# A change to a kernel

A Trainium2 kernel in raw Bass. Each change is traced through the code before it is run; then its result is given, and at the end why.

## The inputs

From the reference program:

~~~python
kernel_name = 'mk_seq_postln_d4_jaxref_r8_c793d2'
~~~

The reference program's inputs, by name, type and shape:

~~~text
L0_attn_x: float32 [8, 256, 128]
L0_attn_Wq: float32 [128, 128]
L0_attn_bq: float32 [128]
L0_attn_Wk: float32 [128, 128]
L0_attn_bk: float32 [128]
L0_attn_Wv: float32 [128, 128]
L0_attn_bv: float32 [128]
L0_attn_Wp: float32 [128, 128]
L0_attn_bp: float32 [128]
L0_ffn_w1: float32 [128, 512]
L0_ffn_b1: float32 [512]
L0_ffn_w2: float32 [512, 128]
L0_ffn_b2: float32 [128]
L1_attn_W_q: float32 [1024, 128]
L1_attn_W_k: float32 [1024, 128]
L1_attn_W_v: float32 [1024, 128]
L1_attn_W_o: float32 [128, 1024]
L1_ffn_gate_w: float32 [8, 128]
L1_ffn_w1: float32 [8, 128, 448]
L1_ffn_w2: float32 [8, 448, 128]
L1_ffn_w3: float32 [8, 128, 448]
L2_attn_Win: float32 [128, 128]
L2_attn_bin_: float32 [128]
L2_attn_A_log: float32 [128, 64]
L2_attn_B: float32 [128, 64]
L2_attn_C: float32 [128, 64]
L2_attn_Dp: float32 [128]
L2_attn_dt: float32 [128]
L2_attn_Wout: float32 [128, 128]
L2_attn_bout: float32 [128]
L2_ffn_weight: float32 [128, 128]
L2_ffn_ln_gamma: float32 [128]
L2_ffn_ln_beta: float32 [128]
L3_attn_W_in: float32 [644, 128]
L3_attn_conv_w: float32 [384, 1, 4]
L3_attn_conv_b: float32 [384]
L3_attn_dt_bias: float32 [4]
L3_attn_A_log: float32 [4]
L3_attn_D: float32 [4]
L3_attn_norm_w: float32 [256]
L3_attn_W_out: float32 [128, 256]
L3_ffn_W_r: float32 [128, 128]
L3_ffn_W_k: float32 [128, 128]
L3_ffn_W_v: float32 [128, 128]
L3_ffn_mu_r: float32 [128]
L3_ffn_mu_k: float32 [128]
~~~

## The kernel

This version passes the check below. Parts that the changes do not touch are left out, as marked.

~~~python
from contextlib import ExitStack
import numpy as np
import concourse.bass as bass
from concourse import mybir
ALU = mybir.AluOpType
ACT = mybir.ActivationFunctionType
AX = mybir.AxisListType
F32 = mybir.dt.float32
BF16 = mybir.dt.bfloat16
P = 128
BATCH = 8
SEQ = 256
NTOK = BATCH * SEQ
NT = NTOK // P
NC = 4
CT = NT // NC
# ... lines 17 to 27 left out
D_INNER, N_HEADS3, HEAD3 = 256, 4, 64
# ... lines 29 to 36 left out
def build(nc, I, fwd_dram, inv_dram, out, levels=LEVELS):
    with ExitStack() as ctx:
        def sb(name, shape, dt=F32):
            return ctx.enter_context(nc.sbuf_tensor(name, shape, dt))
        def sem(name):
            return ctx.enter_context(nc.semaphore(name))
        ps = ctx.enter_context(nc.psum_tensor("ps", [P, 8, BANK], F32))
        x_tok = sb("x_tok", [P, NT, P])
        xT = sb("xT", [P, NTOK])
        wT = sb("wT", [P, 3084])
        ident = sb("ident", [P, P])
        ones = sb("ones", [P, P])
        tri = sb("tri", [P, P])
        below = sb("below", [P, P])
# ... lines 51 to 61 left out
        cols = sb("cols", [P, 40])
        A = sb("arena_a", [P, 20900])
        B = sb("arena_b", [P, 21700])
        def carve(arena, at, *dims):
            n = int(np.prod(dims))
            v = arena[:, at:at + n]
            if len(dims) == 1:
                return v
            names = ["a", "b", "c", "d"][:len(dims)]
            return v.rearrange(f"p ({' '.join(names)}) -> p {' '.join(names)}",
# ... lines 72 to 78 stand in the diff
        s_w1 = sem("weights_l1_loaded")
        s_wr = sem("weights_rest_loaded")
        s_kw = sem("ssm_parameters_loaded")
        s_four = sem("fourier_loaded")
        s_cols = sem("columns_loaded")
        s_const = sem("constants_ready")
        N_CONST = 10
        N_COLS = 12
        s_pool = sem("pool_chain")
        s_dve = sem("dve_chain")
# ... lines 89 to 95 stand in the diff
        s_tp = sem("x_transposed_in_psum")
        s_xT = sem("xT_ready")
        s_wtp = sem("weights_transposed")
        s_wev = sem("weights_T_ready")
        w1s = carve(A, 10112, FFN0)
        w2s = carve(A, 10624, 4, P)
# ... lines 102 to 112 left out
        wgroups = [
# ... lines 114 to 117 left out
            ([w3in_nat[:, k, :] for k in range(4)], W3IN, s_wr, 16 * N_WR),
            ([w3in_nat[:, 4, :], w3dt_nat[0:N_HEADS3, :]], W3IN + 512, s_wr, 16 * N_WR),
# ... lines 120 to 124 left out
        x_in = I["L0_attn_x"].rearrange("b (t p) c -> p (b t) c", p=P)
        x_out = out.rearrange("b (t p) c -> p (b t) c", p=P)
# ... lines 127 to 260 left out
        xc = carve(B, 0, 3, NTOK)
        cT = carve(B, 6144, NTOK)
        xs = carve(B, 8192, NT, N_HEADS3, HEAD3)
# ... lines 264 to 267 left out
        (d_v, d_n, d_l, d_dt, d_a) = (carve(B, 20560 + 64 * k, NT, N_HEADS3) for k in range(5))
        ssv = carve(B, 21020, NT)
        rms = carve(B, 21040, NT)
        hd = carve(B, 21060, 3, N_HEADS3)
        dsk = carve(B, 21072, N_HEADS3)
        sqj = carve(B, 21080, 2, D_INNER)
        sz = carve(A, 6144, NT, D_INNER)
        xdd = carve(A, 10240, 2, 2, N_HEADS3, HEAD3)
        lmat = carve(A, 14400, 2, 2, N_HEADS3, P)
        xraw = carve(A, 0, 3, NTOK)
        state = carve(A, 16448, 2, D_INNER)
        b_tok = carve(A, 16960, 2, NSTATE)
        xend = carve(A, 17088, 2, N_HEADS3, HEAD3)
        yst = carve(A, 17600, 2, N_HEADS3, HEAD3)
        dexp = carve(A, 18112, 2, BATCH, N_HEADS3)
        s_hd = sem("ssd_head_constants_loaded")
        s_cum = sem("ssd_tile_decays_in_psum")
        s_dexp = sem("ssd_tile_decays_ready")
# ... lines 286 to 291 left out
        s_dtp = sem("ssd_dt_in_psum")
        s_sp1 = sem("ssd_minus_abs_ready")
        s_ea = sem("ssd_exp_alog")
        s_sp2 = sem("ssd_log_ready")
        s_a = sem("ssd_decay_ready")
        s_z = sem("ssd_z_in_psum")
        s_sz = sem("ssd_silu_z_ready")
        s_xbc = sem("ssd_xbc_in_psum")
# ... lines 300 to 332 left out
        s_rp = sem("mix_r_in_psum")
        s_rs = sem("mix_sigmoid_ready")
        s_ew = [sem(f"moe_weights_loaded_{r}") for r in range(2)]
        BURST = (2, 4, 5, 7)
        def normalised(layer, c):
# ... lines 338 to 350 stand in the diff
                    for k, n in enumerate(["bq", "bk", "bv"]):
                        sp.dma_start(bqkv[:, P * k:P * (k + 1)], I["L0_attn_" + n].partition_broadcast(P)).then_inc(s_b0, 16)
                    sp.dma_start(bias_tok[:, 0, :], I["L0_attn_bp"].partition_broadcast(P)).then_inc(s_b0, 16)
            sp.dma_start(w1s[:], I["L0_ffn_w1"]).then_inc(s_wf, 16)
            sp.dma_start(w2s[:], I["L0_ffn_w2"].rearrange("(j p) e -> p j e", p=P)).then_inc(s_wf, 16)
            sp.dma_start(b1c[:], I["L0_ffn_b1"].rearrange("(j p) -> p j", p=P),
                         allow_slow_non_contiguous=True).then_inc(s_wf, 16)
            sp.dma_start(bias_tok[:, 1, :], I["L0_ffn_b2"].partition_broadcast(P)).then_inc(s_wf, 16)
            for k, n in enumerate(["W_q", "W_k", "W_v"]):
                sp.dma_start(l1w[:, k, :, :], I["L1_attn_" + n].rearrange("(j p) c -> p j c", p=P)).then_inc(s_w1, 16)
            sp.dma_start(l1wo, I["L1_attn_W_o"]).then_inc(s_w1, 16)
            for dst, src in [(gate_nat[0:EXPERTS, :], I["L1_ffn_gate_w"]), (win_nat, I["L2_attn_Win"]),
                             (wout_nat, I["L2_attn_Wout"]),
                             (w3in_nat, I["L3_attn_W_in"][0:640, :].rearrange("(k p) c -> p k c", p=P)),
                             (w3dt_nat[0:N_HEADS3, :], I["L3_attn_W_in"][640:644, :]),
                             (w3out_nat, I["L3_attn_W_out"]), (wrkv_nat[:, 0, :], I["L3_ffn_W_r"]),
                             (wrkv_nat[:, 1, :], I["L3_ffn_W_k"]), (wrkv_nat[:, 2, :], I["L3_ffn_W_v"])]:
                sp.dma_start(dst, src).then_inc(s_wr, 16)
            for dst, src in [(kA, I["L2_attn_A_log"]), (kB, I["L2_attn_B"]), (kC, I["L2_attn_C"]),
                             (cols[:, 0:1], I["L2_attn_dt"].rearrange("(p a) -> p a", a=1)),
                             (dpr[0:1, :], I["L2_attn_Dp"].rearrange("(a c) -> a c", a=1))]:
                sp.dma_start(dst, src).then_inc(s_kw, 16)
            sp.dma_start(bias_tok[:, 2, :], I["L2_attn_bout"].partition_broadcast(P)).then_inc(s_four, 16)
            sp.dma_start(four, fwd_dram.rearrange("(k p) f -> p k f", p=P)).then_inc(s_four, 16)
            sp.dma_start(finv, inv_dram.rearrange("(k p) t -> p k t", p=P)).then_inc(s_four, 16)
            for dst, src in [(bin_tok, I["L2_attn_bin_"].partition_broadcast(P)), (bw, I["L2_ffn_weight"]),
                             (hd[:, 0, :], I["L3_attn_A_log"].partition_broadcast(P)),
                             (hd[:, 1, :], I["L3_attn_dt_bias"].partition_broadcast(P)),
                             (dsk, I["L3_attn_D"].partition_broadcast(P))]:
                sp.dma_start(dst, src).then_inc(s_hd, 16)
            for col, name in [(1, "L2_ffn_ln_gamma"), (2, "L2_ffn_ln_beta"), (22, "L3_ffn_mu_r"), (23, "L3_ffn_mu_k")]:
                sp.dma_start(cols[:, col:col + 1], I[name].rearrange("(p a) -> p a", a=1)).then_inc(s_cols, 16)
            for k in range(3):
                sp.dma_start(cols[:, 3 + k:4 + k], I["L3_attn_conv_b"][P * k:P * (k + 1)].rearrange("(p a) -> p a", a=1)
                             ).then_inc(s_cols, 16)
                sp.dma_start(cols[:, 6 + 4 * k:10 + 4 * k],
                             I["L3_attn_conv_w"][P * k:P * (k + 1)].rearrange("p a j -> p (a j)")).then_inc(s_cols, 16)
            for k in range(2):
                sp.dma_start(cols[:, 20 + k:21 + k], I["L3_attn_norm_w"][P * k:P * (k + 1)].rearrange("(p a) -> p a", a=1)
                             ).then_inc(s_cols, 16)
            if levels > 3:
                for e in range(EXPERTS):
                    if e == 0:
                        sp.wait_ge(s_out, 2 * NC)
                        sp.wait_ge(s_ab, 8)
                    if e >= 2:
                        sp.wait_ge(s_eop, 2 * (e - 1))
                    sp.dma_start(ew1[e % 2], I["L1_ffn_w1"][e]).then_inc(s_ew[e % 2], 16)
                    sp.dma_start(ew3[e % 2], I["L1_ffn_w3"][e]).then_inc(s_ew[e % 2], 16)
# ... lines 400 to 407 stand in the diff
            n = [0]
            def link(ins):
                n[0] += 1
                ins.then_inc(s_pool, 1)
                pool.wait_ge(s_pool, n[0])
# ... lines 413 to 429 left out
            link(g.memset(tri[:], 1.0))
            g.affine_select(out=tri[:], in_=tri[:], compare_op=ALU.is_ge, fill=0.0, base=0,
# ... lines 432 to 438 left out
            link(g.memset(below[:], 1.0))
            g.affine_select(out=below[:], in_=below[:], compare_op=ALU.is_gt, fill=0.0, base=0,
# ... lines 441 to 443 left out
            def add_bias(level, c, slot):
                pool.wait_ge(s_tp, NC * level + c + 1)
                xc = x_tok[:, CT * c:CT * (c + 1), :]
                g.tensor_tensor(xc, xc, bias_tok[:, slot, :].unsqueeze(1).broadcast_to([P, CT, P]),
                                ALU.add).then_inc(s_xb, 1)
            def normaliser(stats, scale, offset, c, eps):
                t = slice(CT * c, CT * (c + 1))
                g.tensor_scalar(offset[:, t], stats[:, t, 0], -1.0, None, ALU.mult)
                link(g.tensor_scalar(scale[:, t], stats[:, t, 1], eps, None, ALU.add))
# ... lines 453 to 464 left out
            for s in range(BATCH + 8):
                if s < BATCH:
# ... lines 467 to 470 left out
                    g.tensor_tensor(qk, qk, gmax[:, t, :].unsqueeze(3).broadcast_to([P, 2, 32, HDIM0]),
                                    ALU.subtract).then_inc(s_qsub, 1)
                if 1 <= s <= BATCH:
# ... lines 474 to 477 left out
                    g.tensor_tensor(qk, qk, grec[:, t, :].unsqueeze(3).broadcast_to([P, 2, 32, HDIM0]),
                                    ALU.mult).then_inc(s_qk, 1)
                if 4 <= s < BATCH + 4:
# ... lines 481 to 483 left out
                    g.tensor_tensor(o0[:, t, :], o0[:, t, :], qkv[:, t, 0:P], ALU.add).then_inc(s_o0, 1)
# ... lines 485 to 488 left out
            if levels > 1:
# ... lines 490 to 493 left out
                for c in range(NC):
# ... lines 495 to 498 left out
                    g.tensor_tensor(kexp[:, q, :], iota_l[:].unsqueeze(1).broadcast_to([P, 16, P]),
                                    ka2[:, q].unsqueeze(2).broadcast_to([P, 16, P]), ALU.mult).then_inc(s_kprod, 1)
# ... lines 501 to 505 left out
            if levels > 3:
                for t in range(NT):
# ... lines 508 to 510 left out
                    g.tensor_tensor(comb[:, t % 4].rearrange("p (e s) -> p e s", s=CAP), disp[:, t % 4],
                                    r_pr[:, t, :].unsqueeze(2).broadcast_to([P, EXPERTS, CAP]),
# ... lines 513 to 515 left out
            if levels > 4:
# ... lines 517 to 519 left out
                for hb in range(2):
                    bs = slice(4 * hb, 4 * hb + 4)
                    for k, op in enumerate([ALU.subtract, ALU.add]):
# ... lines 523 to 533 left out
            if levels > 6:
                def decay_matrices(b):
                    if b >= 2:
                        pool.wait_ge(s_lp, 2 * (b - 1))
                    g.tensor_tensor(lmat[:, b % 2], below[:].unsqueeze(1).unsqueeze(1).broadcast_to([P, 2, N_HEADS3, P]),
                                    d_a[:, 2 * b:2 * b + 2, :].unsqueeze(3).broadcast_to([P, 2, N_HEADS3, P]),
                                    ALU.mult).then_inc(s_lm, 1)
                pool.wait_ge(s_a, 1)
# ... lines 542 to 544 left out
                def decayed_x(b):
# ... lines 546 to 548 left out
                    g.tensor_tensor(xend[:, b % 2], xs[:, 2 * b, :, :],
                                    dexp[:, 0, b, :].unsqueeze(2).broadcast_to([P, N_HEADS3, HEAD3]),
                                    ALU.mult).then_inc(s_xe, 1)
                pool.wait_ge(s_dexp, 1)
                decayed_x(0)
                for b in range(BATCH):
# ... lines 555 to 559 left out
                    g.tensor_tensor(second, second, yst[:, b % 2], ALU.add).then_inc(s_yd2, 1)
# ... lines 561 to 563 left out
                    pool.wait_ge(s_sz, 2 * NC)
                    g.tensor_tensor(ygt[:, b % 2], ygt[:, b % 2], sz[:, 2 * b:2 * b + 2, :], ALU.mult).then_inc(s_yg, 1)
# ... lines 566 to 572 left out
            if levels > 7:
                for c in range(NC):
                    b = slice(2 * c, 2 * c + 2)
                    pool.wait_ge(s_xT, 7 * NC + c + 1)
# ... lines 577 to 582 left out
        def _(act):
            a = nc.scalar
            def weights_out(k):
# ... lines 586 to 588 left out
                a.activation(wT[:, col:col + w], ps[:, weights_bank(k), 0:w], ACT.Copy).then_inc(s_wev, 1)
            def pair_of_banks(bank):
                return ps[:, bank:bank + 2, :].rearrange("p k c -> p (k c)")[:, 0:ST * P]
            def xT_out(level, c):
                act.wait_ge(s_tp, NC * level + c + 1)
                a.activation(xT[:, CHUNK * c:CHUNK * (c + 1)], ps[:, c, :], ACT.Copy).then_inc(s_xT, 1)
            def normalise(dst, scale, offset, c, signal):
                last = c == NC - 1
                for i in range(CT * c, CT * (c + 1) - (2 if last else 0)):
                    ins = a.activation(dst[:, i, :], x_tok[:, i, :], ACT.Identity, bias=offset[:, i:i + 1],
                                       scale=scale[:, i:i + 1])
                ins.then_inc(signal, 1 if last else 2)
            def ln_apply(layer, c):
# ... lines 602 to 610 stand in the diff
                    a.activation(e, e, ACT.Exp).then_inc(s_qexp, 1)
                if 2 <= s < BATCH + 2:
                    b = s - 2
                    act.wait_ge(s_qtp, b + 1)
                    a.activation(q0T[:, 256 * b:256 * (b + 1)], ps[:, 7, 0:256], ACT.Copy).then_inc(s_q0T, 1)
                if 5 <= s < BATCH + 5:
                    b = s - 5
                    act.wait_ge(s_otp, b + 1)
                    a.activation(o0T[:, 256 * b:256 * (b + 1)], ps[:, 2, 0:256], ACT.Copy).then_inc(s_o0T, 1)
                if s == BATCH:
                    act.wait_ge(s_kw, 16 * 5)
                    a.activation(kE, kA, ACT.Exp, scale=-1.0).then_inc(s_ke, 1)
# ... lines 623 to 626 left out
            for k in range(4):
                act.wait_ge(s_ab, k + 1)
                a.activation(l1A[:, 4 * k:4 * k + 4, :], ps[:, 4 + k, :].rearrange("p (h c) -> p h c", c=P),
                             ACT.Copy).then_inc(s_abs, 1)
            if levels > 1:
                for c in range(NC):
                    xT_out(1, c)
                    if c >= 2:
                        act.wait_ge(s_out, NC + c - 1)
                    for j in range(4):
                        act.wait_ge(s_h0, 4 * c + j + 1)
                        a.activation(h0T[:, c % 2, j, :], ps[:, 4 + j, :], ACT.Gelu,
                                     bias=b1c[:, j:j + 1]).then_inc(s_g0, 1)
                for k in range(4):
                    act.wait_ge(s_ab, 4 + k + 1)
                    a.activation(l1B[:, 4 * k:4 * k + 4, :], ps[:, 4 + k, :].rearrange("p (h c) -> p h c", c=P),
                                 ACT.Copy).then_inc(s_abs, 1)
            if levels > 2:
                for c in range(NC):
                    xT_out(2, c)
                for k in range(2):
                    act.wait_ge(s_g, k + 1)
                    a.activation(gram[:, 4 * k:4 * k + 4, :], ps[:, 4 + k, :].rearrange("p (h c) -> p h c", c=P),
                                 ACT.Copy).then_inc(s_gs, 1)
                for g in range(BATCH // GB + 1):
                    if g < BATCH // GB:
                        for b in range(GB):
                            for j in (0, 2):
# ... lines 655 to 657 left out
                                a.activation(gbuf[:, g % 2, 4 * j:4 * j + 4, P * b:P * (b + 1)],
                                             ps[:, 4 + j, :].rearrange("p (h c) -> p h c", c=P),
                                             ACT.Copy).then_inc(s_gba, 1)
                            if g == 1 and b == 0:
                                act.wait_ge(s_kaw, 2)
                                a.activation(kg2, ka2, ACT.Exp, scale=float(P)).then_inc(s_kg, 1)
                            if g in (1, 2):
# ... lines 665 to 667 left out
                                a.activation(kexp[:, q, :], kexp[:, q, :], ACT.Exp).then_inc(s_kexp, 1)
                    if g >= 1:
                        q = g - 1
                        act.wait_ge(s_m, q + 1)
                        a.activation(l1M[:, GB * q:GB * (q + 1), :],
                                     ps[:, q % 4, 0:GB * P].rearrange("p (b c) -> p b c", c=P),
                                     ACT.Copy, scale=float(HDIM1) ** -0.5).then_inc(s_ms, 1)
                for c in range(NC):
                    ln_apply(2, c)
                    if levels > 3 and c:
                        xT_out(3, c - 1)
            if levels > 3:
                xT_out(3, NC - 1)
                act.wait_ge(s_lsub, 1)
                a.activation(r_pr, r_lg, ACT.Exp).then_inc(s_lexp, 1)
                def combT_out(t):
                    act.wait_ge(s_ctp, t + 1)
                    a.activation(combT[:, t, :], pair_of_banks(2 * (t % 2)), ACT.Copy).then_inc(s_cT, 1)
                for b in range(BATCH):
                    act.wait_ge(s_xdp, 2 * b + 1)
                    a.activation(xd[:, 0:4, b, :], ps[:, 4 + 2 * (b % 2), 0:HALF_SLOTS].rearrange("p (e s) -> p e s", s=CAP),
                                 ACT.Copy).then_inc(s_xda, 1)
                    if b == 0:
                        act.wait_ge(s_kfp, 1)
                        a.activation(kf, ps[:, 6, :].rearrange("p (m c) -> p m c", c=P), ACT.Copy).then_inc(s_kf, 1)
# ... lines 693 to 695 left out
                def outT(e):
                    for hb in range(2):
                        act.wait_ge(s_eop, 2 * e + hb + 1)
                        a.activation(eoT[:, 4 * hb:4 * hb + 4, e, :],
                                     ps[:, 2 * (e % 2) + hb, 0:HALF_SLOTS].rearrange("p (b s) -> p b s", s=CAP),
                                     ACT.Copy).then_inc(s_eoT, 1)
                for n in range(EXPERTS * 2 * NFB):
# ... lines 703 to 706 left out
                    a.activation(esil[0:FB, n % 2, :], ps[0:FB, 4 + n % 2, 0:HALF_SLOTS], ACT.Silu).then_inc(s_sil, 1)
# ... lines 708 to 713 left out
                for b in range(BATCH):
                    act.wait_ge(s_eot, b + 1)
                    a.activation(eo[:, b].rearrange("p k c -> p (k c)"), pair_of_banks(4 + 2 * (b % 2)),
                                 ACT.Copy).then_inc(s_eo, 1)
            if levels > 4:
                for c in range(NC):
                    xT_out(4, c)
                for c in range(NC):
                    act.wait_ge(s_y, c + 1)
                    a.activation(yT[:, CHUNK * c:CHUNK * (c + 1)], ps[:, c, :], ACT.Copy).then_inc(s_yT, 1)
                for c in range(NC):
                    ln_apply(4, c)
            if levels > 5:
# ... lines 727 to 730 left out
                for c in range(NC):
                    act.wait_ge(s_tp, NC * 5 + c + 1)
                    a.activation(xnT[:, CHUNK * c:CHUNK * (c + 1)], ps[:, c, :], ACT.Identity,
                                 bias=cols[:, 2:3], scale=cols[:, 1:2]).then_inc(s_xT, 1)
                for c in range(NC):
                    ln_apply(5, c)
            if levels > 6:
                act.wait_ge(s_hd, 80)
# ... lines 739 to 748 stand in the diff
                        act.wait_ge(s_conv, 3 * c + k + 1)
                        a.activation(xc[:, k, t], xc[:, k, t], ACT.Silu).then_inc(s_xc, 1)
                    act.wait_ge(s_conv, 3 * c + 3)
                    a.activation(xc[0:NSTATE, 2, t], xc[0:NSTATE, 2, t], ACT.Silu).then_inc(s_xc, 1)
                    a.activation(cT[0:NSTATE, t], xc[NSTATE:P, 2, t], ACT.Silu).then_inc(s_xc, 1)
                for c in range(NC):
                    t = slice(CHUNK * c, CHUNK * (c + 1))
# ... lines 756 to 774 stand in the diff
                        act.wait_ge(s_sq, b)
                    for i in range(2):
                        t = 2 * b + i
                        ins = a.activation(sqj[:, i], ygt[:, b % 2, i, :], ACT.Square, accum_out=ssv[:, t:t + 1])
                    ins.then_inc(s_sq, 1)
                def yT_out(b):
                    act.wait_ge(s_yt, b + 1)
                    a.activation(ygT[:, :, SEQ * b:SEQ * (b + 1)], ps[:, 3, :].rearrange("p (k t) -> p k t", k=2),
                                 ACT.Copy).then_inc(s_ygT, 1)
                def decays_out(p):
# ... lines 785 to 787 left out
                    a.activation(mring[:, p % 3], ps[:, 4 + p % 2, :].rearrange("p (h k t) -> p h k t", h=2, k=2),
                                 ACT.Exp).then_inc(s_le, 1)
                decays_out(0)
                decays_out(1)
                for p in range(2 * BATCH):
                    b, half = divmod(p, 2)
                    if half == 0:
                        act.wait_ge(s_stp, b + 1)
                        a.activation(state[0:NSTATE, b % 2], ps[0:NSTATE, 6, 0:D_INNER], ACT.Copy).then_inc(s_st, 1)
                    if p + 2 < 2 * BATCH:
                        decays_out(p + 2)
                    if half == 0 and b in (2, 4):
                        convolved(b // 2 + 1)
# ... lines 801 to 807 left out
            if levels > 7:
                for c in range(NC):
                    act.wait_ge(s_tp, NC * 7 + c + 1)
                    a.activation(xpad[:, 2 * c:2 * c + 2, 1:SEQ + 1], ps[:, c, :].rearrange("p (b t) -> p b t", b=2),
                                 ACT.Copy).then_inc(s_xT, 1)
# ... lines 813 to 821 left out
        def _(dve):
            v = nc.vector
            n = [0]
            def link(ins):
                n[0] += 1
                ins.then_inc(s_dve, 1)
                dve.wait_ge(s_dve, n[0])
            def ln_stats(layer, c, bias_count=None):
# ... lines 830 to 834 left out
                xc_tok = x_tok[:, t, :]
                if layer == 5:
                    link(v.scalar_tensor_tensor(out=xc_tok, in0=out, scalar=cols[:, 38:39], in1=xc_tok,
                                                op0=ALU.mult, op1=ALU.add))
                elif layer == 6:
                    dve.wait_ge(s_rms, c + 1)
                    for i in range(CT):
                        k = CT * c + i
                        ins = v.scalar_tensor_tensor(out=x_tok[:, k, :], in0=out[:, i, :], scalar=rms[:, k:k + 1],
                                                     in1=x_tok[:, k, :], op0=ALU.mult, op1=ALU.add)
                    link(ins)
                elif layer == 7:
                    dve.wait_ge(s_rs, c + 1)
                    link(v.tensor_tensor(gate_r[:, t, :], out, gate_r[:, t, :], ALU.mult))
                    link(v.tensor_tensor(xc_tok, gate_r[:, t, :], xc_tok, ALU.add))
                else:
                    link(v.tensor_tensor(xc_tok, out, xc_tok, ALU.add))
                for i in range(CT * c, CT * (c + 1)):
                    ins = v.bn_stats(bn[:, i, :], x_tok[:, i, :])
# ... lines 854 to 857 left out
            def normalise(dst, stats, scale, tiles):
                for i in tiles:
                    ins = v.tensor_scalar(dst[:, i, :], x_tok[:, i, :], stats[:, i, 0:1], scale[:, i:i + 1],
                                          ALU.subtract, ALU.mult)
                return ins
            def ln_apply(layer, c):
                dve.wait_ge(s_rstd, NC * layer + c + 1)
                normalise(x_tok, mv, rstd, range(CT * c, CT * (c + 1))).then_inc(s_xtok, 2)
            def layer_norm(layer, bias_from=None):
# ... lines 867 to 870 left out
                if layer in BURST:
                    dve.wait_ge(s_rstd, NC * layer + NC)
                    normalise(x_tok, mv, rstd, (NT - 2, NT - 1)).then_inc(s_xtok, 1)
# ... lines 874 to 948 left out
            if levels > 3:
# ... lines 950 to 964 left out
                link(v.scalar_tensor_tensor(out=r_p2, in0=r_oh, scalar=-2.0, in1=r_pr, op0=ALU.mult, op1=ALU.add))
# ... lines 966 to 970 left out
                v.tensor_tensor(r_mask, r_oh, r_s, ALU.add).then_inc(s_mask, 1)
                dve.wait_ge(s_mask, 1)
                dve.wait_ge(s_cnt, 1)
                pair = lambda x: x.rearrange("p (b two) e -> p b two e", two=2)
                v.tensor_tensor(pair(r_pos), ps[:, 5, 0:NT * EXPERTS].rearrange("p (two b e) -> p b two e", two=2, e=EXPERTS),
                                pair(r_mask), ALU.mult).then_inc(s_pos, 1)
                def dispatch(t):
# ... lines 978 to 980 left out
                    v.tensor_tensor(disp[:, t % 4], iota_slot[:].unsqueeze(1).broadcast_to([P, EXPERTS, CAP]),
                                    r_pos[:, t, :].unsqueeze(2).broadcast_to([P, EXPERTS, CAP]),
# ... lines 983 to 989 left out
                v.tensor_tensor(ktok[0:1, 0, :], ktok[0:1, 0, :], dpr[0:1, :], ALU.add).then_inc(s_kt, 1)
# ... lines 991 to 1007 left out
            if levels > 4:
                dve.wait_ge(s_hd, 80)
                def u_out(c):
                    dve.wait_ge(s_u, c + 1)
                    v.tensor_tensor(u_tok[:, CT * c:CT * (c + 1), :], ps[:, c, :].rearrange("p (t c) -> p t c", c=P),
                                    bin_tok.unsqueeze(1).broadcast_to([P, CT, P]), ALU.add).then_inc(s_us, 1)
                for c in range(3):
                    u_out(c)
                for hb in range(2):
                    for k, (um, km) in enumerate([(0, 0), (0, 2), (2, 2), (2, 0)]):
                        dve.wait_ge(s_uf, 2 * hb + k // 2 + 1)
                        dve.wait_ge(s_kf, 1)
                        v.tensor_tensor(prod[:, 4 * hb + k], ps[:, 4 + um:6 + um, :].rearrange("p m (b c) -> p m b c", c=P),
                                        kf[:, km:km + 2, :].unsqueeze(2).broadcast_to([P, 2, 4, P]),
# ... lines 1022 to 1025 left out
            if levels > 5:
                for c in range(NC):
                    dve.wait_ge(s_xtok, normalised(4, c))
                    for i in range(CT * c, CT * (c + 1)):
                        ins = v.bn_stats(bn[:, i, :], x_tok[:, i, :])
# ... lines 1031 to 1036 left out
                v.tensor_reduce(cols[:, 24:25], bw, AX.X, ALU.add, apply_absolute_value=True)
                for c in range(NC):
                    dve.wait_ge(s_xT, 5 * NC + c + 1)
                    ins = v.tensor_reduce(cols[:, 25 + c:26 + c], xnT[:, CHUNK * c:CHUNK * (c + 1)], AX.X, ALU.max,
                                          apply_absolute_value=True)
                link(ins)
                v.tensor_reduce(cols[:, 29:30], cols[:, 25:29], AX.X, ALU.max).then_inc(s_gmx, 1)
                dve.wait_ge(s_gt, 1)
                v.tensor_reduce(cols[0:1, 36:37], ps[0:1, 4, 0:P], AX.X, ALU.max).then_inc(s_gm1, 1)
                dve.wait_ge(s_gb2, 1)
                gam, beta, thr, nthr = cols[:, 30:31], cols[:, 34:35], cols[:, 35:36], cols[:, 37:38]
                link(v.tensor_copy(cols[:, 30:32], ps[:, 5, 0:2]))
                v.reciprocal(cols[:, 32:33], gam)
                link(v.tensor_scalar(beta, cols[:, 31:32], 1.0 / (P * P), None, ALU.mult))
                v.tensor_scalar(cols[:, 33:34], cols[:, 32:33], 128.0, None, ALU.mult)
                v.tensor_scalar(cols[:, 38:39], gam, beta, 1.0 / 128.0, ALU.mult, ALU.mult)
                link(v.tensor_scalar(thr, beta, 1e-5, 0.5, ALU.add, ALU.mult))
# ... lines 1054 to 1057 left out
                for c in range(NC):
                    t = slice(CHUNK * c, CHUNK * (c + 1))
                    link(v.tensor_scalar(xqT[:, t], xnT[:, t], cols[:, 33:34], QCLIP, ALU.mult, ALU.min))
                    v.tensor_scalar(xqT[:, t], xqT[:, t], -QCLIP, None, ALU.max).then_inc(s_xq, 1)
                layer_norm(5)
            if levels > 6:
                for k in range(2):
# ... lines 1065 to 1079 stand in the diff
                    acc = xc[:, k, CHUNK * c:CHUNK * (c + 1)].rearrange("p (b t) -> p b t", b=2)
                    for j in range(1, 4):
                        ins = v.scalar_tensor_tensor(out=acc[:, :, j:SEQ], in0=src[:, :, 0:SEQ - j],
                                                     scalar=cols[:, 9 + 4 * k - j:10 + 4 * k - j],
                                                     in1=acc[:, :, j:SEQ], op0=ALU.mult, op1=ALU.add)
# ... lines 1085 to 1093 stand in the diff
                        dve.wait_ge(s_yd, b - 1)
                    t = slice(2 * b, 2 * b + 2)
                    src = ps[:, 2, :].rearrange("p (t h e) -> p t h e", t=2, h=N_HEADS3)
                    v.tensor_tensor(xs[:, t, :, :], src, d_dt[:, t, :].unsqueeze(3).broadcast_to([P, 2, N_HEADS3, HEAD3]),
                                    ALU.mult)
                    v.tensor_tensor(xdd[:, b % 2], src,
                                    dsk.unsqueeze(1).unsqueeze(3).broadcast_to([P, 2, N_HEADS3, HEAD3]),
                                    ALU.mult).then_inc(s_xs, 1)
                def scores_out(b):
                    dve.wait_ge(s_gtp, b + 1)
                    v.tensor_tensor(gts[:, b % 2], ps[:, 6, 0:256].rearrange("p (k t) -> p k t", k=2),
                                    tri[:].unsqueeze(1).broadcast_to([P, 2, P]), ALU.mult)
                    v.tensor_copy(b_tok[:, b % 2], ps[:, 6, 256:256 + NSTATE]).then_inc(s_gts, 1)
                def state_y_out(b):
# ... lines 1108 to 1110 left out
                    v.tensor_tensor(yst[:, b % 2], ps[:, 6, 0:D_INNER].rearrange("p (h e) -> p h e", e=HEAD3),
                                    dexp[:, 1, b, :].unsqueeze(2).broadcast_to([P, N_HEADS3, HEAD3]),
                                    ALU.mult).then_inc(s_yi, 1)
                def add_d(b):
# ... lines 1115 to 1119 left out
                    v.tensor_tensor(ygt[:, b % 2], ps[:, ssd_bank(b), :].rearrange("p (t c) -> p t c", t=2),
                                    xdd[:, b % 2].rearrange("p t h e -> p t (h e)"), ALU.add).then_inc(s_yd, 1)
                def mean_square(c):
                    dve.wait_ge(s_sq, 2 * c + 2)
                    t = slice(CT * c, CT * (c + 1))
                    v.tensor_scalar(ssv[:, t], ssv[:, t], 1.0 / D_INNER, 1e-5, ALU.mult, ALU.add).then_inc(s_ssv, 1)
                xs_out(0)
                scores_out(0)
                dve.wait_ge(s_dexp, 1)
                for p in range(2 * BATCH):
# ... lines 1130 to 1132 left out
                    v.tensor_tensor(mring[:, p % 3], mring[:, p % 3], gts[:, b % 2].unsqueeze(1).broadcast_to([P, 2, 2, P]),
# ... lines 1134 to 1148 left out
                    if 1 <= p < 7:
                        taps(2 + (p - 1) // 3, (p - 1) % 3)
# ... lines 1151 to 1156 left out
            if levels > 7:
                for c in range(NC):
                    b = slice(2 * c, 2 * c + 2)
                    dve.wait_ge(s_dif, c + 1)
                    v.scalar_tensor_tensor(out=xk[:, b, :], in0=xdif[:, b, :], scalar=cols[:, 23:24],
                                           in1=xpad[:, b, 0:SEQ], op0=ALU.mult, op1=ALU.add).then_inc(s_xk, 1)
                    v.scalar_tensor_tensor(out=xr[:, b, :], in0=xdif[:, b, :], scalar=cols[:, 22:23],
                                           in1=xpad[:, b, 0:SEQ], op0=ALU.mult, op1=ALU.add).then_inc(s_xr, 1)
# ... lines 1165 to 1169 left out
        def _(pe):
# ... lines 1171 to 1182 left out
                    at += r
                mm.then_inc(s_wtp, 1)
            def x_transpose(level, c):
                if level == 5:
                    pe.wait_ge(s_xh, 2 * (c + 1))
# ... lines 1188 to 1194 stand in the diff
                mm.then_inc(s_tp, 1)
            def xTt(t):
                return xT[:, P * t:P * (t + 1)]
            def half_rows(k):
# ... lines 1199 to 1206 stand in the diff
                    b = s
                    pe.wait_ge(s_xT, b // 2 + 1)
                    if s == 0:
                        pe.wait_ge(s_wev, 1)
                    else:
                        pe.wait_ge(s_qevac, b)
                    for i in range(2):
# ... lines 1214 to 1219 stand in the diff
                    if b >= 1:
                        pe.wait_ge(s_ctxs, b)
                    for i in range(2):
                        t = 2 * b + i
                        mm = te.matmul(ps[:, 6, 0:144], qkv[:, t, P:2 * P], qkv[:, t, 256:400],
# ... lines 1225 to 1231 left out
                if 3 <= s < BATCH + 3:
# ... lines 1233 to 1237 left out
                    else:
                        pe.wait_ge(s_xT, NC)
# ... lines 1240 to 1255 left out
                for c in {7: [0], 9: [1], 13: [2, 3]}.get(s, []):
                    pe.wait_ge(s_o0T, 2 * c + 2 if c < 2 else BATCH)
                    pe.wait_ge(s_onum, 2 * c + 2)
                    for i in range(CT):
                        t = CT * c + i
                        mm = te.matmul(ps[:, c, P * i:P * (i + 1)], o0T[:, P * t:P * (t + 1)], wT[:, WP:WP + P],
# ... lines 1262 to 1277 left out
            if levels > 1:
                pe.wait_ge(s_wf, 64)
                def hidden0(c):
                    x_transpose(1, c)
                    pe.wait_ge(s_xT, NC + c + 1)
# ... lines 1283 to 1303 left out
                for k in range(4):
                    r = half_rows(k)
                    for i in range(4):
                        pair = 4 * (k % 2) + i
                        mm = te.matmul(ps[:, 4 + k, P * i:P * (i + 1)], l1w[r, 2, pair, :],
                                       wT[r, WO1 + P * pair:WO1 + P * (pair + 1)], start=True, stop=True)
                    mm.then_inc(s_ab, 1)
            if levels > 2:
                for c in range(NC):
                    x_transpose(2, c)
                    if c % 2 == 0:
                        pe.wait_ge(s_abs, 8)
                    for b in (2 * c, 2 * c + 1):
                        for i in range(2):
                            mm = te.matmul(ps[:, 4 + b // 4, P * (b % 4):P * (b % 4 + 1)], x_tok[:, 2 * b + i, :],
# ... lines 1319 to 1322 left out
                def sum_heads(g):
                    pe.wait_ge(s_gba, 2 * GB * (g + 1))
                    pe.wait_ge(s_gbv, 2 * GB * (g + 1))
                    pe.wait_ge(s_xT, 2 * NC + g + 1)
# ... lines 1327 to 1346 left out
            if levels > 3:
# ... lines 1348 to 1368 left out
                for t in range(NT):
                    pe.wait_ge(s_xT, 3 * NC + t // CT + 1)
# ... lines 1371 to 1462 left out
            if levels > 4:
                upair = u_tok.rearrange("p (b two) c -> p b two c", two=2)
                def u_in(c):
                    pe.wait_ge(s_xT, 4 * NC + c + 1)
                    for i in range(CT):
                        mm = te.matmul(ps[:, c, P * i:P * (i + 1)], xTt(CT * c + i), wT[:, WIN:WIN + P],
# ... lines 1469 to 1482 left out
                x_transpose(4, 0)
                x_transpose(4, 1)
                u_in(0)
                u_in(1)
                x_transpose(4, 2)
                u_in(2)
                transform(0)
                x_transpose(4, 3)
                u_in(3)
                transform(1)
                for hb in range(2):
# ... lines 1494 to 1500 left out
                    for c in (2 * hb, 2 * hb + 1):
                        pe.wait_ge(s_yT, c + 1)
                        for i in range(CT):
                            t = CT * c + i
                            mm = te.matmul(ps[:, c, P * i:P * (i + 1)], yT[:, P * t:P * (t + 1)], wT[:, WOUT:WOUT + P],
                                           start=True, stop=True)
                        mm.then_inc(s_out, 1)
            if levels > 5:
                for c in range(NC):
                    x_transpose(5, c)
                pe.wait_ge(s_gmx, 1)
                te.transpose(ps[0:1, 4, 0:P], cols[:, 29:30], ident[:]).then_inc(s_gt, 1)
                pe.wait_ge(s_gm1, 1)
                te.matmul(ps[:, 5, 0:1], ones[0:1, :], cols[0:1, 36:37], start=True, stop=True)
                te.matmul(ps[:, 5, 1:2], ones[:], cols[:, 24:25], start=True, stop=True).then_inc(s_gb2, 1)
                pe.wait_ge(s_bwq, 1)
                for c in range(NC):
                    pe.wait_ge(s_xq, c + 1)
                    for i in range(CT):
                        t = CT * c + i
                        mm = te.matmul(ps[:, c, P * i:P * (i + 1)], xqT[:, P * t:P * (t + 1)], bwq, start=True, stop=True)
                    mm.then_inc(s_out, 1)
# ... lines 1523 to 1541 stand in the diff
                        for i in range(2):
# ... lines 1543 to 1552 stand in the diff
                        pe.wait_ge(s_xs, b)
                    else:
                        pe.wait_ge(s_acc, 12)
                    for i in range(2):
                        for k in range(2):
                            t = 2 * b + i
                            mm = te.transpose(ps[:, 2, 256 * i + P * k:256 * i + P * (k + 1)],
                                              xc[:, k, P * t:P * (t + 1)], ident[:])
                    mm.then_inc(s_xsp, 1)
                def scores(b):
# ... lines 1563 to 1565 left out
                    for i in range(2):
                        t = slice(SEQ * b + P * i, SEQ * b + P * (i + 1))
                        te.matmul(ps[:, 6, P * i:P * (i + 1)], xc[0:NSTATE, 2, t], cT[0:NSTATE, t], start=True, stop=True)
                    te.transpose(ps[:, 6, 256:256 + NSTATE], xc[0:NSTATE, 2, SEQ * b:SEQ * b + P],
                                 ident[0:NSTATE, 0:NSTATE]).then_inc(s_gtp, 1)
                def decays(p):
# ... lines 1572 to 1575 left out
                    for h in range(2):
                        for i in range(2):
                            mm = te.matmul(ps[:, 4 + p % 2, P * (2 * h + i):P * (2 * h + i + 1)],
                                           lmat[:, b % 2, i, 2 * half + h, :], tri[:], start=True, stop=True)
# ... lines 1580 to 1598 left out
                def out3(c):
# ... lines 1600 to 1604 left out
                    for i in range(CT):
                        t = CT * c + i
                        for k in range(2):
                            mm = te.matmul(ps[:, out3_bank(c), P * i:P * (i + 1)], ygT[:, k, P * t:P * (t + 1)],
                                           wT[:, W3OUT + P * k:W3OUT + P * (k + 1)], start=(k == 0), stop=(k == 1))
# ... lines 1610 to 1615 left out
                pe.wait_ge(s_dexp, 1)
                pe.wait_ge(s_sz, 2 * NC)
# ... lines 1618 to 1647 left out
            if levels > 7:
                pe.wait_ge(s_mv, 6 * NC + 2)
                for c in range(NC):
                    x_transpose(7, c)
                for c in range(NC + 1):
                    if c < NC:
# ... lines 1654 to 1657 left out
                        te.matmul(ps[:, 4 + c % 2, :], wT[:, WK:WK + P], xk[:, b, :], start=True, stop=True).then_inc(s_kp, 1)
# ... lines 1659 to 1691 left out
~~~

## The check

Each version is built for the chip and then run in the instruction-level simulator with its race detector on. The run must end, and the outputs must be finite and agree with the reference within bounds. A version can fail by a data race, a semaphore race, a deadlock, NaN or inf, wrong values, a read of memory that it has not written, or a refusal by the build. The simulator fills memory that was never written with NaN and refuses most reads of bytes that still belong to an earlier tile.

## Change 1, to the kernel above

~~~diff
--- before.py
+++ after.py
@@ -72,7 +72,8 @@
                                **{k: d for k, d in zip(names[1:], dims[1:])})
         WQKV, WP, WO1, GATE, WIN, WOUT, W3IN, W3OUT, WR, WK, WV = (
             0, 384, 512, 1536, 1544, 1672, 1800, 2444, 2700, 2828, 2956)
-        s_x = sem("x_loaded")
+        s_x = [sem(f"x_loaded_{c}") for c in range(NC)]
+        s_stored = sem("result_stored")
         s_w0 = sem("weights_l0_loaded")
         s_b0 = sem("biases_l0_loaded")
         s_wf = sem("weights_ffn0_loaded")
@@ -89,7 +90,6 @@
         s_actc = sem("act_chain")
         s_out = sem("layer_out_ready")
         s_xb = sem("bias_added_to_x")
-        s_res = sem("residual_in_x_tok")
         s_mv = sem("mean_var_ready")
         s_rstd = sem("rstd_ready")
         s_xtok = sem("x_tok_normalised")
@@ -338,13 +338,15 @@
             return 2 * (NC * layer + c + 1)
         def out3_bank(c):
             return 0 if c < 2 else c
+        def xbc_bank(n):
+            return (4, 5, 6, 2, 3)[n % 5]
         def ssd_bank(b):
             return 1 if b % 2 else 7
         block = ctx.enter_context(nc.Block())
         @block.sync
         def _(sp):
             for c in range(NC):
-                sp.dma_start(x_tok[:, CT * c:CT * (c + 1), :], x_in[:, CT * c:CT * (c + 1), :]).then_inc(s_x, 16)
+                sp.dma_start(x_tok[:, CT * c:CT * (c + 1), :], x_in[:, CT * c:CT * (c + 1), :]).then_inc(s_x[c], 16)
                 if c == 0:
                     for k, n in enumerate(["Wq", "Wk", "Wv", "Wp"]):
                         sp.dma_start(l0w[:, k, :], I["L0_attn_" + n]).then_inc(s_w0, 16)
@@ -400,8 +402,8 @@
                     sp.dma_start(ew2[e % 2][0:FB], I["L1_ffn_w2"][e].rearrange("(j p) m -> p j m", p=FB)).then_inc(s_ew[e % 2], 16)
             for c in range(NC):
                 sp.wait_ge(s_xtok, normalised(levels - 1, c))
-                sp.dma_start(x_out[:, CT * c:CT * (c + 1), :], x_tok[:, CT * c:CT * (c + 1), :]).then_inc(s_x, 16)
-            sp.wait_ge(s_x, 16 * 2 * NC)
+                sp.dma_start(x_out[:, CT * c:CT * (c + 1), :], x_tok[:, CT * c:CT * (c + 1), :]).then_inc(s_stored, 16)
+            sp.wait_ge(s_stored, 16 * NC)
         @block.gpsimd
         def _(pool):
             g = nc.gpsimd
@@ -602,9 +604,10 @@
                 act.wait_ge(s_rstd, NC * layer + c + 1)
                 normalise(x_tok, rstd, nmr, c, s_xtok)
             weights_out(0)
-            for c in range(NC):
-                xT_out(0, c)
+            xT_out(0, 0)
             for s in range(BATCH + 5):
+                if s + 1 < NC:
+                    xT_out(0, s + 1)
                 if s < BATCH:
                     act.wait_ge(s_qsub, s + 1)
                     e = qkv[:, 2 * s:2 * s + 2, 0:256]
@@ -739,10 +742,12 @@
                 a.activation(hd[:, 2, :], hd[:, 0, :], ACT.Exp).then_inc(s_ea, 1)
                 for c in range(NC):
                     xT_out(6, c)
-                act.wait_ge(s_sp1, 1)
-                a.activation(d_n, d_n, ACT.Exp).then_inc(s_actc, 1)
-                act.wait_ge(s_actc, 1)
-                a.activation(d_l, d_n, ACT.Ln, bias=1.0).then_inc(s_sp2, 1)
+                def z_out(c):
+                    for k in range(2):
+                        act.wait_ge(s_z, 2 * c + k + 1)
+                        i = CT * c + 2 * k
+                        a.activation(sz[:, i:i + 2, :], ps[:, k, :].rearrange("p (t c) -> p t c", t=2),
+                                     ACT.Silu).then_inc(s_sz, 1)
                 def convolved(c):
                     t = slice(CHUNK * c, CHUNK * (c + 1))
                     for k in range(2):
@@ -756,19 +761,23 @@
                     for k in range(3):
                         n = 3 * c + k
                         act.wait_ge(s_xbc, n + 1)
-                        a.activation(xraw[:, k, t], ps[:, 2 + n % 5, :], ACT.Copy)
-                        a.activation(xc[:, k, t], ps[:, 2 + n % 5, :], ACT.Identity, bias=cols[:, 3 + k:4 + k],
+                        a.activation(xraw[:, k, t], ps[:, xbc_bank(n), :], ACT.Copy)
+                        a.activation(xc[:, k, t], ps[:, xbc_bank(n), :], ACT.Identity, bias=cols[:, 3 + k:4 + k],
                                      scale=cols[:, 9 + 4 * k:10 + 4 * k]).then_inc(s_acc, 1)
-                    for k in range(2):
-                        act.wait_ge(s_z, 2 * c + k + 1)
-                        i = CT * c + 2 * k
-                        a.activation(sz[:, i:i + 2, :], ps[:, k, :].rearrange("p (t c) -> p t c", t=2),
-                                     ACT.Silu).then_inc(s_sz, 1)
-                    if c >= 2:
-                        convolved(c - 2)
-                act.wait_ge(s_cum, 1)
-                a.activation(dexp, ps[:, 7, 64:128].rearrange("p (k b h) -> p k b h", k=2, b=BATCH),
-                             ACT.Exp).then_inc(s_dexp, 1)
+                    if c == 0:
+                        act.wait_ge(s_sp1, 1)
+                        a.activation(d_n, d_n, ACT.Exp).then_inc(s_actc, 1)
+                        act.wait_ge(s_actc, 1)
+                        a.activation(d_l, d_n, ACT.Ln, bias=1.0).then_inc(s_sp2, 1)
+                    if c == 1:
+                        act.wait_ge(s_cum, 1)
+                        a.activation(dexp, ps[:, 7, 64:128].rearrange("p (k b h) -> p k b h", k=2, b=BATCH),
+                                     ACT.Exp).then_inc(s_dexp, 1)
+                        z_out(0)
+                    if c:
+                        z_out(c)
+                    if c in (1, 3):
+                        convolved(c // 2)
                 def squares(b):
                     act.wait_ge(s_yg, b + 1)
                     if b:
@@ -1065,15 +1074,6 @@
                     w = wT[:, W3OUT + P * k:W3OUT + P * (k + 1)]
                     ins = v.tensor_scalar(w, w, cols[:, 20 + k:21 + k], None, ALU.mult)
                 ins.then_inc(s_nw, 1)
-                head4 = lambda x: x.unsqueeze(1).broadcast_to([P, NT, N_HEADS3])
-                dve.wait_ge(s_dtp, 1)
-                link(v.tensor_tensor(d_v, ps[:, 7, 0:64].rearrange("p (t h) -> p t h", h=N_HEADS3), head4(hd[:, 1, :]), ALU.add))
-                v.scalar_tensor_tensor(out=d_n, in0=d_v, scalar=-1.0, in1=d_v, op0=ALU.mult, op1=ALU.min).then_inc(s_sp1, 1)
-                dve.wait_ge(s_ea, 1)
-                v.tensor_scalar(hd[:, 2, :], hd[:, 2, :], -1.0, None, ALU.mult)
-                dve.wait_ge(s_sp2, 1)
-                link(v.scalar_tensor_tensor(out=d_dt, in0=d_v, scalar=0.0, in1=d_l, op0=ALU.max, op1=ALU.add))
-                v.tensor_tensor(d_a, d_dt, head4(hd[:, 2, :]), ALU.mult).then_inc(s_a, 1)
                 def taps(c, k):
                     dve.wait_ge(s_acc, 3 * c + k + 1)
                     src = xraw[:, k, CHUNK * c:CHUNK * (c + 1)].rearrange("p (b t) -> p b t", b=2)
@@ -1085,9 +1085,20 @@
                         if j < 3:
                             link(ins)
                     ins.then_inc(s_conv, 1)
-                for c in range(2):
-                    for k in range(3):
-                        taps(c, k)
+                taps(0, 0)
+                taps(0, 1)
+                head4 = lambda x: x.unsqueeze(1).broadcast_to([P, NT, N_HEADS3])
+                dve.wait_ge(s_dtp, 1)
+                link(v.tensor_tensor(d_v, ps[:, 7, 0:64].rearrange("p (t h) -> p t h", h=N_HEADS3), head4(hd[:, 1, :]), ALU.add))
+                v.scalar_tensor_tensor(out=d_n, in0=d_v, scalar=-1.0, in1=d_v, op0=ALU.mult, op1=ALU.min).then_inc(s_sp1, 1)
+                dve.wait_ge(s_ea, 1)
+                v.tensor_scalar(hd[:, 2, :], hd[:, 2, :], -1.0, None, ALU.mult)
+                dve.wait_ge(s_sp2, 1)
+                link(v.scalar_tensor_tensor(out=d_dt, in0=d_v, scalar=0.0, in1=d_l, op0=ALU.max, op1=ALU.add))
+                v.tensor_tensor(d_a, d_dt, head4(hd[:, 2, :]), ALU.mult).then_inc(s_a, 1)
+                taps(0, 2)
+                for k in range(3):
+                    taps(1, k)
                 def xs_out(b):
                     dve.wait_ge(s_xsp, b + 1)
                     if b >= 2:
@@ -1188,7 +1199,7 @@
                 elif level:
                     pe.wait_ge(s_xtok, normalised(level - 1, c))
                 else:
-                    pe.wait_ge(s_x, 16 * NC)
+                    pe.wait_ge(s_x[c], 16)
                 for i in range(CT):
                     src = xh if level == 5 else x_tok
                     mm = te.transpose(ps[:, c, P * i:P * (i + 1)], src[:, CT * c + i, :], ident[:])
@@ -1199,8 +1210,7 @@
                 return slice(HDIM1 * (k // 2), HDIM1 * (k // 2) + HDIM1)
             pe.wait_ge(s_const, 2)
             weights_in(0)
-            for c in range(NC):
-                x_transpose(0, c)
+            x_transpose(0, 0)
             pe.wait_ge(s_ones, 1)
             for s in range(BATCH + 6):
                 if s < BATCH:
@@ -1214,6 +1224,8 @@
                         mm = te.matmul(ps[:, 4 + i, 0:384], xTt(2 * b + i), wT[:, WQKV:WQKV + 384],
                                        start=True, stop=True)
                     mm.then_inc(s_qkv, 1)
+                if s + 1 < NC:
+                    x_transpose(0, s + 1)
                 if 2 <= s < BATCH + 2:
                     b = s - 2
                     pe.wait_ge(s_qk, b + 1)
@@ -1523,19 +1535,26 @@
             if levels > 6:
                 for c in range(NC):
                     x_transpose(6, c)
-                for t in range(NT):
-                    pe.wait_ge(s_xT, 6 * NC + t // CT + 1)
-                    mm = te.matmul(ps[:, 7, N_HEADS3 * t:N_HEADS3 * (t + 1)], xTt(t), wT[:, W3IN + 640:W3IN + 644],
-                                   start=True, stop=True)
-                mm.then_inc(s_dtp, 1)
                 for c in range(NC):
                     xcs = xT[:, CHUNK * c:CHUNK * (c + 1)]
+                    pe.wait_ge(s_xT, 6 * NC + c + 1)
                     for k in range(3):
                         n = 3 * c + k
                         if n >= 5:
                             pe.wait_ge(s_acc, n - 4)
-                        te.matmul(ps[:, 2 + n % 5, :], wT[:, W3IN + P * (2 + k):W3IN + P * (3 + k)], xcs,
+                        te.matmul(ps[:, xbc_bank(n), :], wT[:, W3IN + P * (2 + k):W3IN + P * (3 + k)], xcs,
                                   start=True, stop=True).then_inc(s_xbc, 1)
+                    if c == 0:
+                        for t in range(NT):
+                            pe.wait_ge(s_xT, 6 * NC + t // CT + 1)
+                            mm = te.matmul(ps[:, 7, N_HEADS3 * t:N_HEADS3 * (t + 1)], xTt(t), wT[:, W3IN + 640:W3IN + 644],
+                                           start=True, stop=True)
+                        mm.then_inc(s_dtp, 1)
+                    if c == 1:
+                        pe.wait_ge(s_a, 1)
+                        apair = d_a.rearrange("p (b two) h -> p b two h", two=2)
+                        te.matmul(ps[:, 7, 64:96], below[:], apair[:, :, 0, :], start=True, stop=True)
+                        te.matmul(ps[:, 7, 96:128], tri[:], apair[:, :, 1, :], start=True, stop=True).then_inc(s_cum, 1)
                     for k in range(2):
                         if c:
                             pe.wait_ge(s_sz, 2 * (c - 1) + k + 1)
@@ -1543,10 +1562,6 @@
                             mm = te.matmul(ps[:, k, D_INNER * i:D_INNER * (i + 1)], xTt(CT * c + 2 * k + i),
                                            wT[:, W3IN:W3IN + D_INNER], start=True, stop=True)
                         mm.then_inc(s_z, 1)
-                pe.wait_ge(s_a, 1)
-                apair = d_a.rearrange("p (b two) h -> p b two h", two=2)
-                te.matmul(ps[:, 7, 64:96], below[:], apair[:, :, 0, :], start=True, stop=True)
-                te.matmul(ps[:, 7, 96:128], tri[:], apair[:, :, 1, :], start=True, stop=True).then_inc(s_cum, 1)
                 def x_tokens(b):
                     pe.wait_ge(s_xc, 4 * (b // 2) + 2)
                     if b:
~~~

### Trace

1. Hunks in order.
   - `s_x` becomes four semaphores; `s_stored` is added; `s_res` goes.
   - `xbc_bank(n)` gives banks 4,5,6,2,3 in place of 2,3,4,5,6.
   - Input chunk c increments `s_x[c]`; the stores increment `s_stored`, awaited at `16 * NC`.
   - ScalarE level 0: `xT_out(0, s + 1)` moves into the s loop for s = 0..2.
   - ScalarE level 6: the Exp/Ln pair moves after chunk 0, `dexp` and `z_out(0)` into chunk 1, and `convolved(0)`, `convolved(1)` to chunks 1 and 3.
   - VectorE: the dt block moves between `taps(0, 1)` and `taps(0, 2)`.
   - TensorE level 0: the transposes interleave (banks 0..3). Level 6: the dt matmuls follow chunk 0's xbc, and the cum matmuls sit inside chunk 1.

2. Does each `s_x[c]` cover its readers? One DMA adds 16 and TensorE waits `pe.wait_ge(s_x[c], 16)`, the full count that the Trainium skill's DMA page demands. `add_bias` on GpSimd waits `s_tp` at `NC * level + c + 1`, which comes after that transpose. The final wait is 4 x 16 = 64 on `s_stored`, which nothing else increments. No printed line still uses `s_res` or a scalar `s_x`; unprinted uses cannot be checked. The semaphore total rises by three (+4, -1, +1, -1).

3. Level 0, first trips. TensorE transposes chunk 0 into bank 0 and ScalarE copies it (`s_xT` = 1). At s=0, qkv(0) waits `s_xT` 1 and `s_wev` 1, writes banks 4 and 5, then `x_transpose(0, 1)` fills bank 1 (`s_tp` = 2). ScalarE at s=0 waits `s_tp` 2, making `s_xT` 2, before it waits `s_qsub` 1. At s=1, qkv(1) needs `s_xT` 1 and `s_qevac` 1, then bank 2 is filled. At s=2, qkv(2) needs `s_xT` 2, which ScalarE gave at s=0, and `s_qevac` 2, then bank 3. ScalarE's copies at s=1 and s=2 wait `s_tp` 3 and 4. Batch 6 needs `s_xT` 4, given at ScalarE's s=2. The printed waits contain no cycle.

4. Could a hidden consumer of `s_tp` close a cycle? `s_tp` 4 now depends on `s_qevac` 2. If GpSimd ran all four `add_bias(0, c)` calls ahead of its loop, `s_qsub` 1 would wait for `s_tp` 4. TensorE would still reach it provided batch 1's evacuation needs no `s_qexp`. The place of those calls (lines 453 to 464 or 485 to 488) and the evacuation are left out, so this remains a residual risk and not a finding.

5. Are banks 0..3 free when the later transposes arrive? In the printed lines qkv uses 4 and 5, the context product 6 and the q0T copy 7. The o0T copy reads bank 2 from s=5, and the layer output enters banks 0 and 1 from s=7. The s=3 block contains `pe.wait_ge(s_xT, NC)`, so chunk copies are complete before TensorE passes that wait. Where the later `weights_in` calls fall is left out.

6. Level 6 banks. For n = 0..2, `xbc_bank` gives 4, 5, 6 after only `s_xT` 6*NC+1. The level-6 transposes occupy 0..3, so pending copies are elsewhere. Banks 4 and 5 last held the level-5 scalars; VectorE copied bank 5 before layer 5's normalisation, on which `x_transpose(6, c)` depends. The dt loop then waits `s_xT` through 6*NC+4, so z in banks 0 and 1 and n = 3, 4 in banks 2 and 3 follow every transpose copy. For n = 5, bank 4 is reused behind `s_acc` 1, the copy of n = 0; for n = 11, bank 5 behind `s_acc` 7, the copy of n = 6. Both are exact, because the sequence still has period five.

7. Is there a deadlock around softplus?
   - ScalarE copies n = 0..2 (`s_acc` = 3), then waits `s_sp1`.
   - VectorE passes `taps(0, 0)` and `taps(0, 1)` with `s_acc` 2, then `s_dtp`, which TensorE posts before any new ScalarE dependence.
   - `s_sp1` releases Exp and Ln, `s_sp2` returns, and `s_a` = 1.
   - TensorE meanwhile issues n = 3, 4, 5 (needing `s_acc` 1), then waits `s_a`, and posts `s_cum`.
   - ScalarE copies n = 3..5, takes `s_cum`, writes `dexp`, then `z_out(0)` from `s_z` 1 and 2, posted in chunk 0.
   - TensorE's z(1) waits `s_sz` 1 and 2; `z_out(1)` waits `s_z` 3 and 4.
   The chain closes without a cycle. `s_ea` was posted before all of it.

8. Convolution counts. `convolved(0)` at c=1 needs `s_conv` up to 3, and `taps(0, 2)` follows the dt block, which is already released. `convolved(1)` at c=3 needs 6, and `taps(1, 2)` needs `s_acc` 6, reached in c=1. Here `c // 2` is 0 for c=1 and 1 for c=3, and the later `convolved(b // 2 + 1)` gives 2 and 3, so each chunk runs once and `s_xc` rises in the same order. The taps still increment `s_conv` in 3c+k order.

9. Bank 7. The dt columns 0..63 are read by VectorE before `s_a`; TensorE writes 64..127 only after `s_a`, and ScalarE reads after `s_cum`. These accesses are ordered by bank as the PSUM page of the Trainium skill requires. The later use of bank 7 as `ssd_bank` follows `pe.wait_ge(s_dexp, 1)`.

10. Do later users of banks 2 to 6 still fit? Last occupants are now n = 8 (2), 9 (3), 10 (4), 11 (5) and 7 (6). TensorE waits `s_sz` 8, whose last increment follows all twelve copies in ScalarE's FIFO, and `x_tokens(0)` waits `s_acc` 12 outright. Bank reuse is closed by these, whatever the rotation.

11. Earlier writes. `xc` and `xraw` are now written before the softplus pair, after `s_xbc` 1. TensorE reached that only after `s_xtok` for all four chunks of layer 5, so earlier quantised matmuls and normalisation are complete. `dexp`, `sz`, `lmat` and `xraw` occupy disjoint arena ranges (18112.., 6144..10240, 14400..16448, 0..6144). `cols` conv operands and `hd` keep their earlier load waits. `apair` is defined in chunk 1, where it is used.

12. Weighing. No printed line gives a fault. The riskiest new access is xbc into banks 2 and 3 after the transposes, closed by the dt loop's `s_xT` waits. The chief remaining doubt is a cycle at level 0 through unprinted GpSimd or VectorE waits on `s_tp`; that would be a deadlock. The forecast is a pass.

Verdict before the run: it passes the check (chance of passing: 83 in 100).

### Result

The version passed the check.

## Why change 1 passed

A near version failed with a data race:

~~~text
RaceCondition: Single-core race (core 0)
READ(xT) without proper synchronization with prior op WRITE(xT) which is Activation instruction #284, but this READ is only synchronized with Activation instructions through #282.
Prior Instruction I-1300 : ACT Activation wait:S[x_transposed_in_psum]>=25 out=[dt.float32@xT_set:[[2048, 128], [1, 512]]] in=[dt.float32@ps_set:[[4096, 128], [1, 512]], 0, 1, 0] func=ActivationFunctionType.Copy  update:S[xT_ready]++1
[cut]
~~~

From that version to this one:

~~~diff
--- before.py
+++ after.py
@@ -339,4 +339,6 @@
         def out3_bank(c):
             return 0 if c < 2 else c
+        def xbc_bank(n):
+            return (4, 5, 6, 2, 3)[n % 5]
         def ssd_bank(b):
             return 1 if b % 2 else 7
@@ -760,6 +762,6 @@
                         n = 3 * c + k
                         act.wait_ge(s_xbc, n + 1)
-                        a.activation(xraw[:, k, t], ps[:, 2 + n % 5, :], ACT.Copy)
-                        a.activation(xc[:, k, t], ps[:, 2 + n % 5, :], ACT.Identity, bias=cols[:, 3 + k:4 + k],
+                        a.activation(xraw[:, k, t], ps[:, xbc_bank(n), :], ACT.Copy)
+                        a.activation(xc[:, k, t], ps[:, xbc_bank(n), :], ACT.Identity, bias=cols[:, 3 + k:4 + k],
                                      scale=cols[:, 9 + 4 * k:10 + 4 * k]).then_inc(s_acc, 1)
                     if c == 0:
@@ -1536,9 +1538,10 @@
                 for c in range(NC):
                     xcs = xT[:, CHUNK * c:CHUNK * (c + 1)]
+                    pe.wait_ge(s_xT, 6 * NC + c + 1)
                     for k in range(3):
                         n = 3 * c + k
                         if n >= 5:
                             pe.wait_ge(s_acc, n - 4)
-                        te.matmul(ps[:, 2 + n % 5, :], wT[:, W3IN + P * (2 + k):W3IN + P * (3 + k)], xcs,
+                        te.matmul(ps[:, xbc_bank(n), :], wT[:, W3IN + P * (2 + k):W3IN + P * (3 + k)], xcs,
                                   start=True, stop=True).then_inc(s_xbc, 1)
                     if c == 0:
~~~

The easiest place to break was the xT read by the layer-6 xbc matmuls. Before the change, the dt loop ran ahead of them, and its `pe.wait_ge(s_xT, 6 * NC + t // CT + 1)` rose to 28, covering all four chunks of `xT`. The change moves that loop behind chunk 0's three matmuls, so those three lose the wait. The added `pe.wait_ge(s_xT, 6 * NC + c + 1)` restores it: at c = 0 it asks for 25.

The near version lacks that line. Its message names a READ of `xT` unordered with I-1300, the ACT Copy that waits `x_transposed_in_psum` >= 25. That is `xT_out(6, 0)`, since 4 x 6 + 0 + 1 = 25. The reader, whose id is cut, is likely the xbc matmul for n = 0. The rule comes from the message: a read must be synchronised with the write before it. The Trainium skill's overview likewise says engines synchronise only through semaphores.

`xbc_bank` removes a second exposure. With only 25 awaited, banks 2 and 3 may still hold transposes that ScalarE is copying, and the old map put n = 0 and 1 there. The new map starts in banks 4, 5 and 6; n = 3 and 4 reach banks 2 and 3 only after the dt loop has waited for 28. The wait without the new map is not run.

On a chip. No chip run of this version is shown, and a pass in the simulator leaves that open.

The trace in hindsight. The forecast was right. Step 6 decided it, but in part: it noted that n = 0..2 start "after only `s_xT` 6*NC+1" and closed the bank reuse correctly. It treated that wait as a bank matter and did not say that it orders the `xT` operand, which is the failure that the near version shows. Step 12 accordingly ranked banks 2 and 3 as the riskiest access. The recounts hold: waits 25 and 28, `s_acc` 1 and 7 for n = 5 and 11, last occupants n = 7 to 11. Steps 4 and 5 rested on left-out lines; the result settles, for the simulator, the doubt about a level-0 deadlock.

To carry over. When a loop holding a semaphore wait is moved behind other instructions of its engine, check each instruction it used to precede for an operand or a PSUM bank that this wait ordered.
